# A change to a kernel

A Trainium2 kernel in raw Bass. Each change is traced through the code before it is run; then its result is given, and at the end why.

## The inputs

From the reference program:

~~~python
kernel_name = 'mk_pixart_seq_d2_seqx_r4_b3f794'
~~~

The reference program's inputs, by name, type and shape:

~~~text
x: float32 [2, 1024, 256]
cond_1024: float32 [2, 256]
ctx_1024: float32 [2, 154, 256]
L0_xcond_ln_gamma: float32 [256]
L0_xcond_ln_beta: float32 [256]
L0_xcond_Wq: float32 [256, 256]
L0_xcond_Wk: float32 [256, 256]
L0_xcond_Wv: float32 [256, 256]
L0_xcond_router_W: float32 [768, 3]
L0_xcond_router_b: float32 [3]
L0_xcond_e_w1: float32 [3, 768, 512]
L0_xcond_e_b1: float32 [3, 512]
L0_xcond_e_w2: float32 [3, 512, 256]
L0_xcond_e_b2: float32 [3, 256]
L0_xcond_gate_w1: float32 [768, 256]
L0_xcond_gate_b1: float32 [256]
L0_xcond_gate_w2: float32 [256, 256]
L0_xcond_gate_b2: float32 [256]
L0_xcond_out_w: float32 [256, 256]
L0_xcond_out_b: float32 [256]
L1_xcond_Wq: float32 [256, 256]
L1_xcond_bq: float32 [256]
L1_xcond_Wkv: float32 [256, 512]
L1_xcond_bkv: float32 [512]
L1_xcond_Wp: float32 [256, 256]
L1_xcond_bp: float32 [256]
L1_xcond_Wss_q: float32 [256, 512]
L1_xcond_bss_q: float32 [512]
L1_xcond_Wss_kv: float32 [256, 512]
L1_xcond_bss_kv: float32 [512]
~~~

## The kernel

This version passes the check below. Parts that the changes do not touch are left out, as marked.

~~~python
from contextlib import ExitStack
import concourse.bass as bass
from concourse import mybir
F32 = mybir.dt.float32
F32R = mybir.dt.float32r
ALU = mybir.AluOpType
ACT = mybir.ActivationFunctionType
AX = mybir.AxisListType
P = 128
BATCH, SEQ, D, CTX = 2, 1024, 256, 154
KC = D // P
TILE = 256
NSUB = TILE // P
# ... lines 14 to 16 left out
EXPERTS, RH = 3, 512
# ... lines 18 to 23 left out
STACK = 96
# ... lines 25 to 31 left out
SLOTS = 6
# ... lines 33 to 50 left out
def shape_constants(np):
    c = np.zeros((P, NCONST), np.float32)
    row = np.arange(P)
    c[:, C_ID:C_ID + P] = np.eye(P)
    c[:, C_HEAD] = row % 32 < DH
    c[:, C_HEAD + 1] = row % 32 >= DH
    for i in range(4):
        c[:, C_ROW + i] = (row >= 64 - TAIL + TAIL * (i % 2)) & (row < 64 + TAIL * (i % 2))
# ... lines 59 to 68 left out
def packed(np, v):
# ... lines 70 to 77 left out
    hidden = np.concatenate([v["L0_xcond_gate_w1"]] + [v["L0_xcond_e_w1"][e] for e in range(EXPERTS)], axis=1)
    second = v["L0_xcond_e_w2"].reshape(EXPERTS * RH, D)
    units = np.stack([rows(hidden[:, UCOLS * u:UCOLS * (u + 1)]) for u in range(NU)])
# ... lines 81 to 106 left out
STEPS = {
    "tensor": {
# ... lines 109 to 113 left out
        "w2": ["m"],
        "cb": ["cb"],
        "mod": ["mod"],
        "bq": ["bq"],
        "keyx": ["t"],
        "key": ["k", "v", "vt"],
        "bias2": ["m"],
        "norm": ["t"],
        "att": ["s"],
        "prob": ["p"],
        "logit": ["l"],
        "z": ["z"],
        "p": ["p"],
        "qx": ["t"],
        "query": ["q"],
        "most": ["s"],
        "row": ["m"],
        "score": ["s"],
        "value": ["v"],
        "proj": ["o"],
        "last": ["o"],
    },
    "scalar": {
        "cv": ["vT", "lt"],
        "ck": ["kT"],
        "fold": ["A"],
        "gsplit": ["h"],
        "unit": ["h"],
        "vw": ["h"],
        "vt": ["h0", "h1", "h"],
        "w2": ["h"],
        "silu": ["tc"],
        "split": ["h"],
        "keyx": ["x0", "x1"],
        "bias2": ["b"],
        "norm": ["n0", "n1"],
# ... lines 150 to 156 stand in the diff
        "xhat": ["xh"],
        "qx": ["x0", "x1"],
        "query": ["q0", "q1"],
        "row": ["h"],
        "score": ["e"],
        "raw": ["v"],
        "out": ["h"],
    },
    "vector": {
        "setup": ["zero", "fill"],
        "bias1": ["b"],
        "fold": ["VR", "RC"],
        "vw": ["l"],
        "vt": ["l"],
        "w2": ["l"],
        "cb": ["cb"],
        "silu": ["sc"],
        "group": ["b"],
        "mod": ["mod"],
        "bq": ["bq"],
        "keyn": ["var"],
        "key": ["k", "kh", "kl", "v", "vt"],
        "ln": ["var"],
# ... lines 180 to 186 stand in the diff
        "res": ["u", "x"],
        "qn": ["var", "shift"],
        "qlow": ["x0", "x1"],
        "query": ["q0", "q1"],
        "most": ["s"],
        "row": ["l"],
        "dup": ["d"],
        "sums": ["r"],
        "out": ["o"],
        "outl": ["l"],
        "proj": ["o"],
        "last": ["o"],
    },
    "gpsimd": {
        "setup2": ["fill", "ones"],
        "gsplit": ["l"],
        "unit": ["l"],
        "split": ["l"],
        "keyn": ["rstd", "xh"],
        "ln": ["rstd"],
        "norm": ["xh"],
        "prob": ["p"],
        "low": ["n"],
        "h": ["l"],
        "qn": ["rstd"],
        "sel": ["s"],
        "zero": ["h", "l0", "l1"],
        "bias": ["x"],
        "sum": ["s"],
    },
}
DELAY = {
    "tensor": {
        "norm": 1.4, "qx": 0.31, "prob": 1.4, "keyx": 0.3, "qx_last": 0.2,
# ... lines 221 to 227 stand in the diff
    "vector": {
        "fold": -0.6, "vw": 0.6, "vt": 0.6, "w2": 0.6, "att": 0.2, "route": 0.4, "logit": 1.6, "z": 1, "evac": 0.5,
        "query": 0, "most": 0.43, "row": 0.4, "proj": 2.5, "last": -0.2, "key": 0.6, "mod": 0.1, "bq": -0.3, "cb": 0,
        "res_last": -1.5, "qn_last": -1.3, "shift_last": -1.1, "qlow_last": 1, "query_last": 1.1, "most_last": 1.5,
        "row_last": 1.2, "proj_last": -10.8, "dup_last": 0.7, "sums_last": -1.6, "out_last": 1.4, "outl_last": 1.4,
    },
    "gpsimd": {
        "h": 0.6, "ln": 0.86, "qn": -0.2, "low": 0.9, "keyn": 1.2, "split": 2.1,
    },
    "sync": {
        "query": 13.4, "row": -3.6, "proj": 1.5, "last": -2.1, "key": -0.9, "place": 11.3, "query_last": 3.7,
        "row_last": -3.6, "stack_last": 1.9,
    },
}
LOOP = 2 * NU
AGAIN = TPB - 1
# ... lines 244 to 250 stand in the diff
    "score": (32, 32.1, 32.1, 32.7, 33.5, 33.7, 34.2, 34.3, 34.3, 35.4, 35.5, 35.6),
    "value": (33.88, 34.18, 35.92, 36.25), "raw": (35.5, 36.9), "sum": (35.3, 36.4), "sums": (38.1, 47.7),
    "out": (38.34, 56.69), "outl": (43.37, 97.85), "bias": 26.2, "proj": 43.6, "last": (16, 59.3), "reload": 45.3, "init": 5.2,
}
PLAN_OF = {
    0: {
        "most": (21.92, 23.13, 24.17, 24.59, 25.33, 27.11, 27.44, 28.14), "qlow": 19.3, "query": 19.9, "qn": 17.5,
        "h": 1.3, "qx": 18.7, "xhat": 18.2,
    },
    1: {
        "logit": 15.4, "z": 0.62,
    },
    3: {
        "vw": 0.9,
    },
    5: {
        "value": (33.8, 34.8, 35.8, 36),
    },
    6: {
        "init": 6.5, "score": (30.5, 30.6, 30.6, 31.3, 31.4, 31.6, 31.9, 31.9, 31.9, 32.5, 32.6, 33),
        "raw": (34.4, 34.5), "proj": 47.7, "most": (21.9, 22, 24.8, 25.8, 26.5, 27.3, 27.4, 28), "ln": 0.9,
        "value": (31.83, 31.84, 34.15, 34.75), "norm": 1.79, "stack": (16.3, 16.7, 21.5, 21.9),
    },
    7: {
        "route": 13.2, "most": (19.2, 19.2, 19.3, 19.4, 19.4, 19.6, 20.3, 20.5), "init": 5.6, "sums": (28.4, 36), "bias": 21,
        "za": -0.73, "score": (22.06, 22.59, 22.73, 23.07, 23.16, 23.16, 23.63, 23.73, 24.03, 24.23, 24.34, 24.54),
        "outl": (33.4, 33.8), "row": (19.96, 21.53), "h": 1.2, "p": 3.5, "last": (39.5, 39.7), "query": 18.06,
        "xhat": 17.7, "ln": 0.5, "value": (23.2, 23.5, 24.7, 25.8), "proj": 38, "logit": 14.9, "out": (27.3, 33.2),
        "raw": (23.1, 28.7), "qlow": 18, "qx": 17.62, "dup": (24.9, 28.7), "step": 1.96,
    },
}
# ... lines 282 to 288 stand in the diff
    "fill": (120.23, 120.27, 120.77, 120.82, 121.09, 121.76, 121.98, 127.05, 127.63, 128.86, 129.54, 129.71, 131.45, 131.47),
    "sel": 114.7, "unstack": 105, "bias2": (26.4, 26.7), "zero": 102.7,
}
def parts_of(t):
    return 2 if t == LAST else 1
def schedule():
    table = []
    def place(slot, *keys):
        for key in keys:
            table.append((slot, key))
    def plan(t, name):
        return PLAN_OF.get(t, {}).get(name, PLAN[name])
    for name in ("setup", "load", "warm"):
        place(-9, (name, 0))
    place(0, ("cv", 0), ("ck", 0), ("cv", 1))
    for name in ("ln", "silu", "group", "gsplit", "setup2", "bias1", "cb", "bq"):
        place(SETUP[name], (name, 0))
    for u in range(NU):
# ... lines 307 to 313 stand in the diff
    place(SETUP["ck"], ("ck", 1))
    for i in range(MODS):
        place(SETUP["mod"][i], ("mod", i))
    for i in range(2):
        for name in ("late", "split", "keyn", "keyx", "key", "fold"):
            place(SETUP[name][i], (name, i))
    for name in ("zero", "sel", "unstack"):
        place(SETUP[name], (name, 0))
    for i in range(2):
        place(SETUP["bias2"][i], ("bias2", i))
    for i in range(FILLS):
        place(SETUP["fill"][i], ("fill", i))
    for t in range(NT):
        at = FIRST + LOOP * t
        for u in range(NU):
            begin = at + u * plan(t, "step")
            for name in ("za", "z", "h", "p"):
                place(begin + plan(t, name), (name, t, u))
            if u == 0:
                place(begin + plan(t, "p"), ("gate", t))
            elif u % 2 == 0:
                place(begin + plan(t, "p"), ("evac", t, u // 2))
            if t == AGAIN:
# ... lines 337 to 343 stand in the diff
        if t >= PLAIN:
            place(at + plan(t, "init"), ("init", t))
        for r in range(GROUPS):
            place(at + plan(t, "stack")[r], ("stack", t, r))
        for c in range(PAIRS):
            place(at + plan(t, "most")[c], ("most", t, 2 * c), ("most", t, 2 * c + 1))
        for w in range(SCORES):
            place(at + plan(t, "score")[w], ("score", t, w))
        for g in range(GROUPS):
            place(at + plan(t, "value")[g], ("value", t, g))
        for h in range(2):
            for name in ("raw", "sum"):
                place(at + plan(t, name)[h], (name, t, h))
        for h in range(parts_of(t)):
            for name in ("row", "dup", "sums", "out", "outl"):
                place(at + plan(t, name)[h], (name, t, h))
        place(at + plan(t, "bias"), ("bias", t))
# ... lines 361 to 372 left out
    placed.sort(key=lambda item: item[0])
    return [key for _, key in placed]
INSTANCE = {
    "row": lambda t, h: t + h, "sums": lambda t, h: t + h, "dup": lambda t, h: t + h, "out": lambda t, h: t + h, "outl": lambda t, h: t + h,
    "lead": lambda t: 0,
    "vw": lambda b, u: NU * b + u, "w2": lambda u: u - 1,
    "z": lambda t, u: NU * t + u, "h": lambda t, u: NU * t + u, "p": lambda t, u: NU * t + u,
    "init": lambda t: t - PLAIN,
    "evac": lambda t, j: EXPERTS * t + j - 1, "most": lambda t, u: NSUB * PAIRS * t + u,
    "score": lambda t, w: SCORES * t + w, "value": lambda t, g: GROUPS * t + g,
    "raw": lambda t, h: 2 * t + h, "sum": lambda t, h: 2 * t + h,
}
def ring_users():
    users = [key for key in order("tensor") if key[0] in ("most", "row", "score") or key[0:2] == ("vw", 1)]
    return {key: (n % MRING, users[n - MRING] if n >= MRING else None) for n, key in enumerate(users)}
def build(nc, a, out):
    with ExitStack() as ctx:
# ... lines 390 to 469 left out
        LG = put("router_logits", [P, NSUB, EXPERTS])
        PR = put("router_probs", [P, 2, NSUB, EXPERTS])
        RT = put("router_small", [P, 3, NSUB])
        MX = put("head_maxima", [P, NSUB, HEADS])
        WSS = put("modulation_w_raw", [P, 2, KC, 2 * D], offset=at[0] + 2 * 4 * NSUB * D)
        X = put("tokens", [P, SLOTS, NSUB, D])
# ... lines 476 to 494 left out
        TB = put("hidden", [P, 2, 512])
        ACC = put("expert_sum", [P, NSUB, D])
        G = put("gate", [P, NSUB, D])
# ... lines 498 to 540 left out
        NMS, SELT, SELB, after = run(weights_at + 2 * 4 * KC * ZCOLS + 4 * ZCOLS, [
            ("max_halves", [MROWS, 2, TILE], F32R), ("head_rows_of_tails", [MROWS, PAIRS // 2, P], F32R), ("head_rows", [MROWS, PAIRS], F32R)])
# ... lines 543 to 546 left out
        XH2, KX, K1, after = run(R1, [("x_hat2", [P, 2, D], F32), ("ctx_mod_T", [P, KC, 224], F32),
                                      ("keys1", [P, KC, KCOLS], F32)])
        keep = R1 + 3 * 4 * KC * TILE
        assert after <= keep
        KMH, KML, VTM, after = run(keep, [("keys1_high", [P, KC, 2, CTX], F32R), ("keys1_low", [P, KC, 2, CTX], F32R),
                                          ("tail_values", [P, D], F32)])
# ... lines 553 to 559 left out
        XH1 = put("x_hat1", [P, NSUB, D], offset=R1 + 2 * 4 * KC * TILE)
        BP, NMH, NML, _ = run(setup_at, [("proj_bias", [P, D], F32), ("max_high", [HEADS, TILE], F32R),
                                         ("max_low", [HEADS, TILE], F32R)])
        bias_at = at[0]
        BV = put("value_bias_row", [P, D])
        PP = put("pair_rows", [KROWS, 2, CTX], F32R)
        BX = put("expert_bias", [P, 2, D], offset=bias_at)
        BX3 = put("expert_bias3", [P, D], offset=columns_at)
        steps_of = {}
        def step_sem(engine, stage):
            made = sem(f"{engine}_{stage}")
            steps_of[id(made)] = STEPS[engine][stage]
            return made
        (tensor_cv, tensor_ck, tensor_fold, tensor_vw, tensor_vt, tensor_w2, tensor_cb, tensor_mod, tensor_bq,
         tensor_keyx, tensor_key, tensor_bias2, tensor_norm, tensor_att, tensor_prob, tensor_logit, tensor_z,
         tensor_p, tensor_qx, tensor_query, tensor_most, tensor_row, tensor_score, tensor_value, tensor_proj,
         tensor_last) = (
# ... lines 577 to 588 stand in the diff
        (gpsimd_setup2, gpsimd_gsplit, gpsimd_unit, gpsimd_split, gpsimd_keyn, gpsimd_ln, gpsimd_norm,
         gpsimd_prob, gpsimd_low, gpsimd_h, gpsimd_qn, gpsimd_sel, gpsimd_zero, gpsimd_bias, gpsimd_sum) = (
            step_sem("gpsimd", s) for s in STEPS["gpsimd"])
        vector_results = sem("vector_results")
        gpsimd_part = sem("gpsimd_part")
        small_loaded = sem("small_loaded")
        fold_loaded = [sem(f"fold{u}_loaded") for u in range(1, NU)]
        gate_w_loaded = sem("gate_w_loaded")
        first_loaded = [sem(f"first{i}_loaded") for i in range(3)]
        bias_placed = sem("bias_placed")
        x_loaded = [sem(f"x_slot{i}_loaded") for i in range(SLOTS)]
        unit_loaded = [sem(f"unit_ring{i}_loaded") for i in range(URING)]
        hidden_bias_loaded = sem("hidden_bias_loaded")
        out_w_loaded = sem("out_w_loaded")
        broadcasts_loaded = sem("broadcasts_loaded")
        modulation_w_loaded = sem("modulation_w_loaded")
        kv_w_loaded = sem("kv_w_loaded")
# ... lines 606 to 621 left out
        def upto(semaphore, key, step):
            names = steps_of[id(semaphore)]
            return instance(key) * len(names) + names.index(step) + 1
# ... lines 625 to 677 left out
        def _(sp):
# ... lines 679 to 686 left out
            def load(key):
# ... lines 688 to 690 left out
                sp.dma_start(X[:, 0, :, :], tokens_of(a["x"], 0)).then_inc(x_loaded[0], 16)
# ... lines 692 to 695 left out
                for i, part in enumerate((BRH, BRL)):
                    for b in range(BATCH):
                        row = STACK + 2 + i
                        sp.dma_start(raw(VWD[row:row + 1, b, :]), raw(part[:, :])).then_inc(bias_placed, 16)
# ... lines 700 to 708 left out
                sp.dma_start(X[:, 1, :, :], tokens_of(a["x"], 1)).then_inc(x_loaded[1], 16)
# ... lines 710 to 719 left out
            def late(key):
# ... lines 721 to 728 left out
                for t in range(2, SLOTS):
                    sp.dma_start(X[:, t, :, :], tokens_of(a["x"], t)).then_inc(x_loaded[t], 16)
                sp.wait_ge(gpsimd_keyn, upto(gpsimd_keyn, ("keyn", 1), "xh"))
                sp.dma_start(BP[:, :], a["proj_b"].partition_broadcast(P)).then_inc(proj_b_loaded, 16)
            def pair_keys(key):
# ... lines 734 to 736 left out
                if b:
                    sp.wait_ge(tensor_w2, upto(tensor_w2, ("w2", NU - 1), "m"))
# ... lines 739 to 744 left out
            def stack(key):
                t, r = key[1:]
                sp.wait_ge(vector_query, upto(vector_query, ("query", t), "q1"))
                if t == LAST:
                    sp.wait_ge(tensor_p, upto(tensor_p, ("p", LAST, NU - 1), "p"))
                elif t:
                    sp.wait_ge(tensor_score, upto(tensor_score, ("score", t - 1, 3 * r + 2), "s"))
# ... lines 752 to 757 left out
            def row(key):
# ... lines 759 to 762 left out
                high, low, rows = row_source(t, h)
                for j in range(2):
                    for i, part in enumerate((high, low)):
# ... lines 766 to 777 left out
            def proj(key):
                t = key[1]
                sp.wait_ge(vector_proj, upto(vector_proj, key, "o"))
                sp.dma_start(tokens_of(out, t), X[:, t % SLOTS, :, :]).then_inc(stored, 16)
            def last(key):
                i = key[1]
                sp.wait_ge(vector_last, upto(vector_last, key, "o"))
                sp.dma_start(tokens_of(out, LAST)[:, i, :], X[:, LAST % SLOTS, i, :]).then_inc(stored, 16)
# ... lines 786 to 792 left out
                    sp.wait_ge(tensor_key, upto(tensor_key, ("key", 1), "vt"))
                sp.dma_start(WS[:, u % 2, :, :], a["units"][u, :, KC:2 * KC, :]).then_inc(again_loaded[u % 2], 16)
            def reload(key):
                t = key[1]
                sp.wait_ge(stored, 16 * (t + 1))
                sp.dma_start(X[:, t % SLOTS, :, :], tokens_of(a["x"], t + SLOTS)).then_inc(x_loaded[t % SLOTS], 16)
            parts = {"load": load, "late": late, "stack": stack, "row": row, "proj": proj, "last": last, "reload": reload, "again": again, "key": pair_keys, "unstack": unstack}
# ... lines 800 to 803 left out
        def _(act):
# ... lines 805 to 849 left out
            def w2(key):
# ... lines 851 to 853 left out
            def split(key):
# ... lines 855 to 857 left out
            def expert_bias(key):
# ... lines 859 to 866 left out
            def keyx(key):
# ... lines 868 to 877 left out
            def norm(key):
                t = key[1]
                act.wait_ge(tensor_norm, upto(tensor_norm, key, "t"))
                if t:
                    act.wait_ge(gpsimd_low, upto(gpsimd_low, ("low", t - 1), "n"))
                for m in range(KC):
                    nc.scalar.activation(NXf[:, m, :], H[:, TILE * m:TILE * m + TILE], ACT.Identity, scale=GAM[:, m:m + 1],
                                         bias=BET[:, m:m + 1]).then_inc(scalar_norm, 1)
            def low(key):
                t = key[1]
                act.wait_ge(scalar_norm, upto(scalar_norm, key, "n1"))
                if t >= 2:
                    act.wait_ge(tensor_z, upto(tensor_z, ("z", t - 2, NU - 1), "z"))
                nc.scalar.copy(NXh[:, t % 2, :, :], NXf[:, :, :]).then_inc(scalar_low, 1)
            def att(key):
                t = key[1]
                act.wait_ge(vector_att, upto(vector_att, key, "t"))
                for s in range(NSUB):
                    nc.scalar.activation(EB[:, s, :], H[:, 256 * s:256 * s + CTX], ACT.Exp, bias=SM0[:, 0, s:s + 1],
                                         accum_out=SM0[:, 1, s:s + 1]).then_inc(scalar_att, 1)
            def route(key):
                t = key[1]
                act.wait_ge(tensor_prob, upto(tensor_prob, key, "p"))
                if t >= 2:
# ... lines 902 to 914 stand in the diff
                act.wait_ge(tensor_z, upto(tensor_z, key, "z"))
                if g >= 2:
                    act.wait_ge(gpsimd_h, upto(gpsimd_h, ("h", (g - 2) // NU, (g - 2) % NU), "l"))
                elif g == 0:
                    act.wait_ge(gpsimd_gsplit, upto(gpsimd_gsplit, ("gsplit", 0), "l"))
                else:
                    act.wait_ge(vector_cb, upto(vector_cb, ("cb", 0), "cb"))
                nc.scalar.activation(TB[:, ring(t, u), :], Z[:, hidden_bank(t, u), :], ACT.Tanh, scale=0.5).then_inc(scalar_z, 1)
            def high(key):
                t, u = key[1:]
                g = NU * t + u
                act.wait_ge(vector_z, upto(vector_z, ("z", t, u), "s"))
                if g >= 2:
                    act.wait_ge(tensor_p, upto(tensor_p, ("p", (g - 2) // NU, (g - 2) % NU), "p"))
                nc.scalar.copy(SH[:, ring(t, u), :], TB[:, ring(t, u), :]).then_inc(scalar_h, 1)
            def gate(key):
                t = key[1]
                act.wait_ge(tensor_p, upto(tensor_p, ("p", t, 0), "p"))
                if t:
                    act.wait_ge(vector_res, upto(vector_res, ("res", t - 1), "u"))
                nc.scalar.activation(G[:, :, :], halves(O[:, :]), ACT.Tanh, scale=0.25).then_inc(scalar_gate, 1)
            def x_hat(key):
                t = key[1]
                act.wait_ge(vector_qn, upto(vector_qn, ("qn", t), "shift"))
                if t:
                    act.wait_ge(tensor_query, upto(tensor_query, ("query", t - 1), "q"))
                else:
                    act.wait_ge(gpsimd_keyn, upto(gpsimd_keyn, ("keyn", 1), "xh"))
                    act.wait_ge(vector_key, upto(vector_key, ("key", 1), "kl"))
                    act.wait_ge(gpsimd_split, upto(gpsimd_split, ("split", 1), "l"))
                for s in range(NSUB):
                    last = nc.scalar.activation(XH1[:, s, :], X[:, t % SLOTS, s, :], ACT.Identity, scale=RS1[:, s:s + 1],
                                                bias=SF1[:, s:s + 1])
                last.then_inc(scalar_xhat, 1)
            def qx(key):
# ... lines 950 to 954 left out
            def query(key):
# ... lines 956 to 958 left out
                if t == 0:
                    act.wait_ge(vector_bq, upto(vector_bq, ("bq", 0), "bq"))
# ... lines 961 to 966 left out
            def row(key):
# ... lines 968 to 975 left out
            def score(key):
# ... lines 977 to 979 left out
                elif t == LAST:
                    act.wait_ge(tensor_value, upto(tensor_value, ("value", NEXT, GROUPS - 1), "v"))
                elif t:
                    act.wait_ge(tensor_proj, upto(tensor_proj, ("proj", t - 1), "o"))
                act.wait_ge(tensor_score, upto(tensor_score, key, "s"))
                nc.scalar.activation(E[:, w % ERING, :], S[:, ring_of[key][0], :], ACT.Exp).then_inc(scalar_score, 1)
            def raws(key):
                t, h = key[1:]
                act.wait_ge(tensor_value, upto(tensor_value, ("value", t, 2 * h + 1), "v"))
                if t == LAST:
                    act.wait_ge(tensor_p, upto(tensor_p, ("p", LAST, NU - 1), "p"))
                elif t:
                    act.wait_ge(vector_out, upto(vector_out, ("out", t - 1, 0), "o"))
                nc.scalar.copy(raw_of(t)[:, 2 * h:2 * h + 2, :], halves(V0[:, :])).then_inc(scalar_raw, 1)
            def outs(key):
                t, h = key[1:]
                g = groups_of(t, h)
# ... lines 997 to 1003 stand in the diff
                if key[0] in parts:
                    parts[key[0]](key)
        @block.vector
        def _(dve):
            v = nc.vector
            results = Count()
            def statistics(own_sem, key, chunks, stats, mean_var, source):
                for s, rows in chunks:
                    v.bn_stats(stats[0:rows, s, :], source(s)[0:rows, :]).then_inc(vector_results, results.one())
                dve.wait_ge(vector_results, results.n)
                for s, rows in chunks:
                    v.bn_aggr(mean_var[0:rows, s, :], stats[0:rows, s, :]).then_inc(vector_results, results.one())
                dve.wait_ge(vector_results, results.n)
                v.tensor_scalar(mean_var[:, :, 1], mean_var[:, :, 1], EPS, None, ALU.add).then_inc(own_sem, 1)
            tokens = [(s, P) for s in range(NSUB)]
            def split_low(dst, full, high):
                return v.tensor_tensor(dst, full, raw(high), ALU.subtract)
# ... lines 1021 to 1055 left out
            def query_bias(key):
# ... lines 1057 to 1059 left out
                dve.wait_ge(tensor_bq, upto(tensor_bq, key, "bq"))
# ... lines 1061 to 1091 left out
            def w2(key):
# ... lines 1093 to 1096 left out
            def bias_out(key):
                dve.wait_ge(tensor_cb, upto(tensor_cb, key, "cb"))
# ... lines 1099 to 1155 left out
            def ln(key):
                t = key[1]
                dve.wait_ge(x_loaded[t % SLOTS], 16 * (t // SLOTS + 1))
                statistics(vector_ln, key, tokens, ST0, MV0, lambda s: X[:, t % SLOTS, s, :])
            def att(key):
# ... lines 1161 to 1166 left out
                v.tensor_reduce(SM0[:, 0, :], bank[:, :, 0:CTX], AX.X, ALU.max, negate=True)
                v.tensor_tensor(LG[:, :, :], bank[:, :, CTX:CTX + EXPERTS],
                                RC[:, b, :].unsqueeze(1).to_broadcast([P, NSUB, EXPERTS]), ALU.add).then_inc(vector_att, 1)
            def prob(key):
                t = key[1]
                dve.wait_ge(scalar_att, upto(scalar_att, ("att", t), "e1"))
                v.reciprocal(SM0[:, 2, :], SM0[:, 1, :]).then_inc(vector_prob, 1)
            def route(key):
                t = key[1]
                dve.wait_ge(scalar_route, upto(scalar_route, key, "pd"))
                split_low(PTl[:, t % 2, :], H[:, 0:TILE], PTh[:, t % 2, :]).then_inc(vector_route, 1)
                split_low(PTD[32:64, t % 2, :], H[32:64, TILE:2 * TILE], PTD[32:64, t % 2, :]).then_inc(vector_route, 1)
            def logit(key):
                t = key[1]
                dve.wait_ge(tensor_logit, upto(tensor_logit, key, "l"))
                dve.wait_ge(vector_att, upto(vector_att, ("att", t), "t"))
                parts_of = H[:, 0:8 * NSUB].rearrange("p (s i e) -> p i s e", i=2, e=4)
# ... lines 1184 to 1197 stand in the diff
                v.scalar_tensor_tensor(out=TB[:, ring(t, u), :], in0=TB[:, ring(t, u), :], scalar=1.0,
                                       in1=Z[:, hidden_bank(t, u), :], op0=ALU.add, op1=ALU.mult).then_inc(vector_z, 1)
# ... lines 1200 to 1206 stand in the diff
                        dve.wait_ge(vector_results, results.n)
                    for s in range(NSUB):
                        p, bias = PR[:, t % 2, s, e:e + 1], BX[:, e, :] if e < 2 else BX3[:, :]
                        if e == 0:
                            last = v.tensor_scalar(ACC[:, s, :], bias, p, None, ALU.mult)
                        else:
                            last = v.scalar_tensor_tensor(out=ACC[:, s, :], in0=bias, scalar=p, in1=ACC[:, s, :],
                                                          op0=ALU.mult, op1=ALU.add)
                    if e < EXPERTS - 1:
                        last.then_inc(vector_results, results.one())
                last.then_inc(vector_init, 1)
            def evac(key):
                t, j = key[1:]
                dve.wait_ge(tensor_p, upto(tensor_p, ("p", t, 2 * j), "p"))
# ... lines 1221 to 1227 stand in the diff
                    bank, p = O[:, D * s:D * s + D], PR[:, t % 2, s, j - 1:j]
                    if j == 1 and t < PLAIN:
                        last = v.tensor_scalar(ACC[:, s, :], bank, p, None, ALU.mult)
                    else:
                        last = v.scalar_tensor_tensor(out=ACC[:, s, :], in0=bank, scalar=p, in1=ACC[:, s, :],
                                                      op0=ALU.mult, op1=ALU.add)
                last.then_inc(vector_evac, 1)
            def res(key):
                t = key[1]
                dve.wait_ge(scalar_gate, upto(scalar_gate, ("gate", t), "g"))
                dve.wait_ge(vector_evac, upto(vector_evac, ("evac", t, EXPERTS), "o"))
                v.scalar_tensor_tensor(out=ACC[:, :, :], in0=G[:, :, :], scalar=1.0, in1=ACC[:, :, :],
                                       op0=ALU.add, op1=ALU.mult).then_inc(vector_res, 1)
                dve.wait_ge(vector_res, upto(vector_res, key, "u"))
                v.tensor_tensor(X[:, t % SLOTS, :, :], ACC[:, :, :], X[:, t % SLOTS, :, :], ALU.add).then_inc(vector_res, 1)
            def qn(key):
                t = key[1]
                dve.wait_ge(vector_res, upto(vector_res, ("res", t), "x"))
                statistics(vector_qn, key, tokens, ST1, MV1, lambda s: X[:, t % SLOTS, s, :])
            def shift(key):
                t = key[1]
                dve.wait_ge(gpsimd_qn, upto(gpsimd_qn, ("qn", t), "rstd"))
                v.scalar_tensor_tensor(out=SF1[:, :], in0=MV1[:, :, 0], scalar=-1.0, in1=RS1[:, :],
                                       op0=ALU.mult, op1=ALU.mult).then_inc(vector_qn, 1)
            def qlow(key):
                t = key[1]
                b = t // TPB
                dve.wait_ge(scalar_qx, upto(scalar_qx, ("qx", t), "x1"))
                for m in range(KC):
                    v.scalar_tensor_tensor(out=XQl[:, m, :], in0=H[:, TILE * m:TILE * m + TILE], scalar=MOD[:, m, b:b + 1],
                                           in1=raw(XQh[:, m, :]), op0=ALU.mult, op1=ALU.subtract).then_inc(vector_qlow, 1)
            def query(key):
# ... lines 1260 to 1265 left out
            def most(key):
# ... lines 1267 to 1270 left out
                v.tensor_reduce(MX[:, s, first:first + step + 1:step], S[:, ring_of[key][0], 0:2 * CTX].rearrange("p (j n) -> p j n", j=2),
                                AX.X, ALU.max).then_inc(vector_most, 1)
            def row(key):
                t, h = key[1:]
                high, low, rows = row_source(t, h)
                dve.wait_ge(scalar_row, upto(scalar_row, key, "h"))
                v.scalar_tensor_tensor(out=low, in0=S[0:rows, ring_of[key][0], 0:TILE], scalar=-1.0, in1=raw(high),
# ... lines 1278 to 1300 left out
            def outs_low(key):
                t, h = key[1:]
                g = groups_of(t, h)
                _, high, both, twice = out_tiles(t)
                dve.wait_ge(scalar_out, upto(scalar_out, key, "h"))
                v.scalar_tensor_tensor(out=both[:, g, :], in0=raw(high[:, g, :]), scalar=CN[:, C_HEAD + 1:C_HEAD + 2], in1=twice[:, g, :],
                                       op0=ALU.mult, op1=ALU.subtract).then_inc(vector_outl, 1)
            def last_add(key):
                i = key[1]
                dve.wait_ge(tensor_last, upto(tensor_last, key, "o"))
                dve.wait_ge(gpsimd_bias, upto(gpsimd_bias, ("bias", LAST), "x"))
                v.tensor_tensor(X[:, LAST % SLOTS, i, :], X[:, LAST % SLOTS, i, :], proj_bank(LAST, i),
                                ALU.subtract).then_inc(vector_last, 1)
            def proj(key):
                t = key[1]
                dve.wait_ge(tensor_proj, upto(tensor_proj, key, "o"))
                dve.wait_ge(gpsimd_bias, upto(gpsimd_bias, key, "x"))
# ... lines 1318 to 1324 stand in the diff
                if key[0] in parts:
                    parts[key[0]](key)
        @block.gpsimd
        def _(pool):
            def rstd(key, var_sem, own_sem, dst, mv):
                pool.wait_ge(var_sem, upto(var_sem, key, "var"))
                nc.gpsimd.tensor_tensor(dst, mv, HALF[:, 0:dst.shape[1]], ALU.pow).then_inc(own_sem, 1)
            def setup_values(key):
                p = nc.gpsimd
                p.memset(MV2[:, :, :], 1.0)
                for b in range(BATCH):
                    p.memset(VA[b][:, :, :], 2.0 ** -100)
                    last = p.memset(VT[b][:, :, :], 0.0)
                last.then_inc(gpsimd_setup2, 1)
                pool.wait_ge(gpsimd_setup2, 1)
                pool.wait_ge(small_loaded, 16)
                for b in range(BATCH):
# ... lines 1342 to 1354 left out
            def keyn(key):
# ... lines 1356 to 1358 left out
                if b:
                    pool.wait_ge(tensor_keyx, upto(tensor_keyx, ("keyx", b - 1), "t"))
# ... lines 1361 to 1368 left out
            def ln(key):
                rstd(key, vector_ln, gpsimd_ln, RS0[:, :], MV0[:, :, 1])
            def qn(key):
                rstd(key, vector_qn, gpsimd_qn, RS1[:, :], MV1[:, :, 1])
            def zeros(key):
                p = nc.gpsimd
                pool.wait_ge(tensor_score, upto(tensor_score, ("score", TPB - 1, SCORES - 1), "s"))
# ... lines 1376 to 1378 left out
                pool.wait_ge(tensor_prob, upto(tensor_prob, ("prob", LAST), "p"))
                pool.wait_ge(tensor_att, upto(tensor_att, ("att", LAST), "s"))
                pool.wait_ge(gpsimd_low, upto(gpsimd_low, ("low", LAST), "n"))
# ... lines 1382 to 1392 left out
            def low(key):
# ... lines 1394 to 1396 left out
            def hidden(key):
# ... lines 1398 to 1404 left out
            def norm(key):
                t = key[1]
                pool.wait_ge(gpsimd_ln, upto(gpsimd_ln, ("ln", t), "rstd"))
                if t:
                    pool.wait_ge(gpsimd_prob, upto(gpsimd_prob, ("prob", t - 1), "p"))
                else:
                    pool.wait_ge(x_loaded[0], 16)
                for s in range(NSUB):
                    last = nc.gpsimd.tensor_scalar(XH0[:, s, :], X[:, t % SLOTS, s, :], MV0[:, s, 0:1], RS0[:, s:s + 1],
                                                   ALU.subtract, ALU.mult)
                last.then_inc(gpsimd_norm, 1)
            def prob(key):
                t = key[1]
                pool.wait_ge(vector_prob, upto(vector_prob, key, "r"))
                if t:
                    pool.wait_ge(tensor_prob, upto(tensor_prob, ("prob", t - 1), "p"))
# ... lines 1421 to 1427 left out
            def split(key):
# ... lines 1429 to 1436 left out
            def projection_bias(key):
# ... lines 1438 to 1441 left out
                x = X[:, t % SLOTS, :, :]
# ... lines 1443 to 1457 left out
            parts = {"setup2": setup_values, "gsplit": gate_split, "unit": unit, "split": split, "keyn": keyn, "ln": ln, "norm": norm, "prob": prob,
                     "low": low, "h": hidden, "qn": qn, "zero": zeros, "sel": select, "bias": projection_bias, "sum": sums}
# ... lines 1460 to 1463 left out
        def _(pe):
# ... lines 1465 to 1544 left out
            def w2(key):
# ... lines 1546 to 1548 left out
                if u == 1:
                    pe.wait_ge(vector_cb, upto(vector_cb, ("cb", 0), "cb"))
                else:
                    pe.wait_ge(vector_w2, upto(vector_w2, ("w2", u - 1), "l"))
# ... lines 1553 to 1584 left out
            def keyx(key):
# ... lines 1586 to 1588 left out
                if b:
                    pe.wait_ge(scalar_keyx, upto(scalar_keyx, ("keyx", b - 1), "x1"))
# ... lines 1591 to 1595 left out
            def pair_keys(key):
                b = key[1]
                pe.wait_ge(scalar_keyx, upto(scalar_keyx, ("keyx", b), "x1"))
# ... lines 1599 to 1601 left out
                else:
                    pe.wait_ge(vector_bq, upto(vector_bq, ("bq", 0), "bq"))
# ... lines 1604 to 1610 left out
            def expert_bias(key):
                i = key[1]
                if i:
                    pe.wait_ge(scalar_bias2, upto(scalar_bias2, ("bias2", 0), "b"))
                else:
                    pe.wait_ge(vector_w2, upto(vector_w2, ("w2", NU - 1), "l"))
# ... lines 1617 to 1620 left out
            def norm(key):
                t = key[1]
                pe.wait_ge(gpsimd_norm, upto(gpsimd_norm, key, "xh"))
                if t:
                    pe.wait_ge(vector_logit, upto(vector_logit, ("logit", t - 1), "l"))
# ... lines 1626 to 1629 left out
            def att(key):
                t = key[1]
                b = t // TPB
                pe.wait_ge(scalar_norm, upto(scalar_norm, ("norm", t), "n1"))
                if t >= 2:
                    pe.wait_ge(vector_query, upto(vector_query, ("query", t - 2), "q1"))
# ... lines 1636 to 1642 left out
            def prob(key):
# ... lines 1644 to 1649 left out
            def logit(key):
                t = key[1]
                b = t // TPB
                pe.wait_ge(vector_route, upto(vector_route, ("route", t), "dl"))
                for s in range(NSUB):
                    c = slice(P * s, P * s + P)
                    mm(H[:, 8 * s:8 * s + 8], PTh[:, t % 2, c], VRC[:, b, 0, :], start=(s == 0), stop=False, skip_group_check=True)
                    mm(H[:, 8 * s:8 * s + 4], PTl[:, t % 2, c], VRC[:, b, 0, 0:4], start=False, stop=False, skip_group_check=True)
                    last = mm(H[:, 8 * s:8 * s + 4], PTD[0:STACK, t % 2, c], VRC[0:STACK, b, 1, 0:4], start=False, stop=True,
                              skip_group_check=True)
                last.then_inc(tensor_logit, 1)
# ... lines 1661 to 1668 left out
            def hidden_first(key):
                t, u = key[1:]
                g = NU * t + u
                if u == 0:
                    pe.wait_ge(gpsimd_low, upto(gpsimd_low, ("low", t), "n"))
                    pe.wait_ge(vector_route, upto(vector_route, ("route", t), "dl"))
# ... lines 1675 to 1683 left out
                if g >= 2:
                    pe.wait_ge(vector_z, upto(vector_z, ("z", (g - 2) // NU, (g - 2) % NU), "s"))
# ... lines 1686 to 1688 left out
            def hidden(key):
                t, u = key[1:]
                hidden_half(t, u, 1).then_inc(tensor_z, 1)
            def second(key):
# ... lines 1693 to 1696 left out
                if t == 0:
                    if u == 0:
                        pe.wait_ge(vector_cb, upto(vector_cb, ("cb", 0), "cb"))
                        pe.wait_ge(vector_vt, upto(vector_vt, ("vt", 1), "l"))
                        pe.wait_ge(gpsimd_gsplit, upto(gpsimd_gsplit, ("gsplit", 0), "l"))
                    else:
                        pe.wait_ge(vector_w2, upto(vector_w2, ("w2", u), "l"))
                elif u == 0:
                    pe.wait_ge(vector_evac, upto(vector_evac, ("evac", t - 1, EXPERTS), "o"))
                if u == 1:
                    pe.wait_ge(scalar_gate, upto(scalar_gate, ("gate", t), "g"))
                elif u in (3, 5):
                    pe.wait_ge(vector_evac, upto(vector_evac, ("evac", t, u // 2), "o"))
# ... lines 1710 to 1719 left out
            def qx(key):
                t = key[1]
                pe.wait_ge(scalar_xhat, upto(scalar_xhat, ("xhat", t), "xh"))
                if t + 2 < NT:
                    pe.wait_ge(scalar_norm, upto(scalar_norm, ("norm", t + 2), "n1"))
                elif t + 1 < NT:
                    pe.wait_ge(vector_logit, upto(vector_logit, ("logit", t + 1), "l"))
                else:
                    pe.wait_ge(vector_query, upto(vector_query, ("query", t - 1), "q1"))
# ... lines 1729 to 1732 left out
            def query(key):
                t = key[1]
                pe.wait_ge(vector_qlow, upto(vector_qlow, ("qlow", t), "x1"))
                if t == 0:
                    pe.wait_ge(gpsimd_split, upto(gpsimd_split, ("split", 0), "l"))
# ... lines 1738 to 1743 left out
            def ring_free(key):
                before = ring_of[key][1]
                if before is None:
                    pe.wait_ge(scalar_keyx, upto(scalar_keyx, ("keyx", 1), "x1"))
# ... lines 1748 to 1752 left out
                elif before[0] == "row":
# ... lines 1754 to 1756 left out
            def most(key):
# ... lines 1758 to 1760 left out
                if t == LAST:
                    if u == 0:
                        pe.wait_ge(last_keys_placed, 16 * (1 + KC) * GROUPS)
                        pe.wait_ge(vector_query, upto(vector_query, ("query", LAST), "q1"))
# ... lines 1765 to 1778 left out
            def row(key):
# ... lines 1780 to 1786 left out
            def score(key):
# ... lines 1788 to 1790 left out
                if t == LAST:
                    if w % (SCORES // 2) == 0:
                        pe.wait_ge(vector_row, upto(vector_row, ("row", LAST, w // (SCORES // 2)), "l"))
# ... lines 1794 to 1811 left out
            def value(key):
                t, g = key[1:]
                b = t // TPB
                pe.wait_ge(scalar_score, upto(scalar_score, ("score", t, 3 * g + 2), "e"))
                if g == 0:
# ... lines 1817 to 1820 left out
                    else:
                        pe.wait_ge(scalar_bias2, upto(scalar_bias2, ("bias2", 1), "b"))
# ... lines 1823 to 1839 left out
            def proj(key):
                t = key[1]
                pe.wait_ge(vector_outl, upto(vector_outl, ("outl", t, 0), "l"))
                if t == NEXT:
                    pe.wait_ge(scalar_query, upto(scalar_query, ("query", LAST), "q1"))
                    pe.wait_ge(vector_query, upto(vector_query, ("query", LAST), "q1"))
                if t == 0:
                    pe.wait_ge(gpsimd_split, upto(gpsimd_split, ("split", 1), "l"))
# ... lines 1848 to 1860 left out
            def fill(key):
                if key[1] == 0:
                    pe.wait_ge(vector_evac, upto(vector_evac, ("evac", LAST, EXPERTS), "o"))
                for _ in range(4):
                    mm(O[:, 0:TILE], WPh[:, 0, 0:P], WPh[:, 0, :], start=True, stop=True)
            parts = {"warm": warm_up, "fill": fill, "cv": context_v, "ck": context_k, "fold": fold, "vw": context_w, "vt": context_tail, "w2": w2, "cb": bias_out, "mod": mod, "bq": query_bias,
                     "keyx": keyx, "key": pair_keys, "bias2": expert_bias, "norm": norm, "att": att, "prob": prob, "logit": logit,
                     "za": hidden_first, "z": hidden, "p": second, "qx": qx, "query": query, "most": most, "row": row,
                     "score": score, "value": value, "proj": proj, "lead": lead, "last": last_proj}
# ... lines 1870 to 1885 left out
~~~

## The check

Each version is built for the chip and then run in the instruction-level simulator with its race detector on. The run must end, and the outputs must be finite and agree with the reference within bounds. A version can fail by a data race, a semaphore race, a deadlock, NaN or inf, wrong values, a read of memory that it has not written, or a refusal by the build. The simulator fills memory that was never written with NaN and refuses most reads of bytes that still belong to an earlier tile.

## Change 1, to the kernel above

~~~diff
--- before.py
+++ after.py
@@ -150,7 +150,7 @@
         "low": ["n"],
         "att": ["e0", "e1"],
         "route": ["pm", "pd"],
-        "logit": ["ex"],
+        "soft": ["ex"],
         "z": ["t"],
         "h": ["h"],
         "gate": ["g"],
@@ -180,7 +180,9 @@
         "att": ["t"],
         "prob": ["r"],
         "route": ["pl", "dl"],
-        "logit": ["l", "s", "prob"],
+        "logit": ["l"],
+        "top": ["s"],
+        "soft": ["prob"],
         "z": ["s"],
         "init": ["b"],
         "evac": ["o"],
@@ -221,7 +223,7 @@
     },
     "scalar": {
         "cv": -4.9, "ck": 0.3, "fold": 0.1, "vw": 0.54, "vt": 0.3, "w2": 0.6, "keyx": 0.6, "norm": 1.9, "att": 0.7,
-        "logit": 1.7, "z": 0.81, "h": 0.3, "gate": 0.4, "qx": 0.4, "query": 0.1, "row": -0.4, "score": 0.2,
+        "soft": -0.8, "z": 0.81, "h": 0.3, "gate": 0.4, "qx": 0.4, "query": 0.1, "row": -0.4, "score": 0.2,
         "out": 1.6, "xhat_last": -0.7, "qx_last": 0.2, "query_last": 0.2, "row_last": 0.5, "score_last": 0,
         "raw_last": 0.1, "out_last": 1.54,
     },
@@ -244,7 +246,7 @@
 FIRST = 5
 PLAN = {
     "dup": (37.2, 49.2), "za": -0.4, "step": 1.99, "z": 0.38, "h": 1.5, "p": 3.3, "again": -6.4, "vw": -38.8,
-    "ln": 0.2, "norm": 1.6, "low": 6.6, "att": 7.9, "prob": 9.1, "route": 12.3, "logit": 14.4, "res": 17.4,
+    "ln": 0.2, "norm": 1.6, "low": 6.6, "att": 7.9, "prob": 9.1, "route": 12.3, "logit": 14.4, "top": 17, "soft": 18.6, "res": 17.4,
     "qn": 18.4, "shift": 18.5, "xhat": 19.3, "qx": 19.54, "qlow": 20.1, "query": 20.7,
     "most": (22.11, 22.29, 23.89, 24.92, 26.01, 26.34, 27.35, 28.05), "row": (29.2, 30.6),
     "stack": (15.3, 16.8, 20.9, 23.1),
@@ -282,7 +284,7 @@
 SETUP = {
     "vw": (1.6, 3, 3.8, 4.5, 6.1, 7.7, 8.2), "vt": (0.8, 2, 2.9, 3.9, 7.1, 9.1, 10.7),
     "unit": (0.99, 2.23, 3.75, 4.08, 9.23, 9.4, 9.94), "w2": (7.4, 10.3, 11.1, 13, 14.2, 17.9), "norm": -0.3,
-    "low": 1.7, "att": 2, "prob": 2.8, "route": 3.8, "logit": 4.75, "cb": 4.3, "bq": 12.2, "split": (8.74, 13.12),
+    "low": 1.7, "att": 2, "prob": 2.8, "route": 3.8, "logit": 4.75, "top": 6.4, "soft": 7.25, "cb": 4.3, "bq": 12.2, "split": (8.74, 13.12),
     "keyn": (11.4, 12.5), "keyx": (12.4, 13.8), "key": (13.4, 17.8), "mod": (9.2, 9.6, 10.3, 10.6), "ck": 10.8,
     "fold": (0.6, 12), "late": (6.6, 14.9), "ln": -6.8, "silu": -0, "group": 1.1, "gsplit": 5.6, "setup2": -12,
     "bias1": -7.9,
@@ -307,7 +309,7 @@
         place(SETUP["unit"][u], ("unit", u))
         place(SETUP["vw"][u], ("vw", 0, u))
         place(SETUP["vt"][u], ("vt", u))
-    for name in ("norm", "low", "att", "prob", "route", "logit"):
+    for name in ("norm", "low", "att", "prob", "route", "logit", "top", "soft"):
         place(SETUP[name], (name, 0))
     for u in range(1, NU):
         place(SETUP["w2"][u - 1], ("w2", u))
@@ -337,7 +339,7 @@
                 place(begin + plan(t, "again"), ("again", u))
                 place(begin + plan(t, "vw"), ("vw", 1, u))
         if t:
-            for name in ("ln", "norm", "low", "att", "prob", "route", "logit"):
+            for name in ("ln", "norm", "low", "att", "prob", "route", "logit", "top", "soft"):
                 place(at - LOOP + plan(t, name), (name, t))
         for name in ("res", "qn", "shift", "xhat", "qx", "qlow", "query"):
             place(at + plan(t, name), (name, t))
@@ -577,12 +579,12 @@
             step_sem("tensor", s) for s in STEPS["tensor"])
         (scalar_cv, scalar_ck, scalar_fold, scalar_gsplit, scalar_unit, scalar_vw, scalar_vt, scalar_w2,
          scalar_silu, scalar_split, scalar_keyx, scalar_bias2, scalar_norm, scalar_low, scalar_att,
-         scalar_route, scalar_logit, scalar_z, scalar_h, scalar_gate, scalar_xhat, scalar_qx, scalar_query,
+         scalar_route, scalar_soft, scalar_z, scalar_h, scalar_gate, scalar_xhat, scalar_qx, scalar_query,
          scalar_row, scalar_score, scalar_raw, scalar_out) = (
             step_sem("scalar", s) for s in STEPS["scalar"])
         (vector_setup, vector_bias1, vector_fold, vector_vw, vector_vt, vector_w2, vector_cb, vector_silu,
          vector_group, vector_mod, vector_bq, vector_keyn, vector_key, vector_ln, vector_att, vector_prob,
-         vector_route, vector_logit, vector_z, vector_init, vector_evac, vector_res, vector_qn, vector_qlow,
+         vector_route, vector_logit, vector_top, vector_soft, vector_z, vector_init, vector_evac, vector_res, vector_qn, vector_qlow,
          vector_query, vector_most, vector_row, vector_dup, vector_sums, vector_out, vector_outl, vector_proj,
          vector_last) = (
             step_sem("vector", s) for s in STEPS["vector"])
@@ -902,13 +904,13 @@
                     act.wait_ge(tensor_z, upto(tensor_z, ("z", t - 2, NU - 1), "z"))
                 nc.scalar.copy(PTh[:, t % 2, :], H[:, 0:TILE]).then_inc(scalar_route, 1)
                 nc.scalar.copy(PTD[0:STACK, t % 2, :], H[0:STACK, TILE:2 * TILE]).then_inc(scalar_route, 1)
-            def logit(key):
-                t = key[1]
-                act.wait_ge(vector_logit, upto(vector_logit, key, "s"))
+            def soft(key):
+                t = key[1]
+                act.wait_ge(vector_top, upto(vector_top, ("top", t), "s"))
                 for s in range(NSUB):
                     last = nc.scalar.activation(PR[:, t % 2, s, :], LG[:, s, :], ACT.Exp, bias=RT[:, 0, s:s + 1],
                                                 accum_out=RT[:, 1, s:s + 1])
-                last.then_inc(scalar_logit, 1)
+                last.then_inc(scalar_soft, 1)
             def hidden(key):
                 t, u = key[1:]
                 g = NU * t + u
@@ -997,7 +999,7 @@
                 act.wait_ge(vector_out, upto(vector_out, key, "o"))
                 nc.scalar.copy(out_tiles(t)[1][:, g, :], out_tiles(t)[3][:, g, :]).then_inc(scalar_out, 1)
             parts = {"setup": setup, "silu": silu, "cv": context_v, "ck": context_k, "fold": fold, "gsplit": gate_split, "unit": unit, "vw": context_w, "vt": context_tail,
-                     "w2": w2, "split": split, "bias2": expert_bias, "keyx": keyx, "norm": norm, "low": low, "att": att, "route": route, "logit": logit,
+                     "w2": w2, "split": split, "bias2": expert_bias, "keyx": keyx, "norm": norm, "low": low, "att": att, "route": route, "soft": soft,
                      "z": hidden, "h": high, "gate": gate, "xhat": x_hat, "qx": qx, "query": query, "row": row,
                      "score": score, "raw": raws, "out": outs}
             for key in order("scalar"):
@@ -1184,14 +1186,20 @@
                 v.tensor_tensor(LG[:, :, :], LG[:, :, :], parts_of[:, 1, :, 0:EXPERTS], ALU.add).then_inc(vector_results, results.one())
                 dve.wait_ge(vector_results, results.n)
                 v.tensor_tensor(LG[:, :, :], LG[:, :, :], parts_of[:, 0, :, 0:EXPERTS], ALU.add).then_inc(vector_logit, 1)
-                dve.wait_ge(vector_logit, upto(vector_logit, key, "l"))
-                v.tensor_reduce(RT[:, 0, :], LG[:, :, :], AX.X, ALU.max, negate=True).then_inc(vector_logit, 1)
-                dve.wait_ge(scalar_logit, upto(scalar_logit, key, "ex"))
+            def top(key):
+                t = key[1]
+                dve.wait_ge(vector_logit, upto(vector_logit, ("logit", t), "l"))
+                if t:
+                    dve.wait_ge(scalar_soft, upto(scalar_soft, ("soft", t - 1), "ex"))
+                v.tensor_reduce(RT[:, 0, :], LG[:, :, :], AX.X, ALU.max, negate=True).then_inc(vector_top, 1)
+            def soft(key):
+                t = key[1]
+                dve.wait_ge(scalar_soft, upto(scalar_soft, key, "ex"))
                 v.reciprocal(RT[:, 2, :], RT[:, 1, :]).then_inc(vector_results, results.one())
                 dve.wait_ge(vector_results, results.n)
                 for s in range(NSUB):
                     last = v.tensor_scalar(PR[:, t % 2, s, :], PR[:, t % 2, s, :], RT[:, 2, s:s + 1], None, ALU.mult)
-                last.then_inc(vector_logit, 1)
+                last.then_inc(vector_soft, 1)
             def hidden(key):
                 t, u = key[1:]
                 dve.wait_ge(scalar_z, upto(scalar_z, key, "t"))
@@ -1200,7 +1208,7 @@
             def init(key):
                 t = key[1]
                 dve.wait_ge(scalar_bias2, upto(scalar_bias2, ("bias2", 1), "b"))
-                dve.wait_ge(vector_logit, upto(vector_logit, ("logit", t), "prob"))
+                dve.wait_ge(vector_soft, upto(vector_soft, ("soft", t), "prob"))
                 dve.wait_ge(vector_res, upto(vector_res, ("res", t - 1), "x"))
                 for e in range(EXPERTS):
                     if e:
@@ -1221,7 +1229,7 @@
                 if j == 1 and t >= PLAIN:
                     dve.wait_ge(vector_init, upto(vector_init, ("init", t), "b"))
                 elif j == 1:
-                    dve.wait_ge(vector_logit, upto(vector_logit, ("logit", t), "prob"))
+                    dve.wait_ge(vector_soft, upto(vector_soft, ("soft", t), "prob"))
                 else:
                     dve.wait_ge(vector_evac, upto(vector_evac, ("evac", t, j - 1), "o"))
                 for s in range(NSUB):
@@ -1318,7 +1326,7 @@
                 v.tensor_tensor(X[:, t % SLOTS, :, :], X[:, t % SLOTS, :, :], halves((H if t == NEXT else V0)[:, :]), ALU.subtract).then_inc(vector_proj, 1)
             parts = {"setup": setup, "bias1": hidden_bias, "silu": silu, "group": groups, "fold": fold,
                      "vw": context_w, "vt": context_tail, "w2": w2, "cb": bias_out, "mod": mod, "bq": query_bias, "keyn": keyn, "key": pair_keys, "ln": ln,
-                     "att": att, "prob": prob, "route": route, "logit": logit, "z": hidden, "init": init, "evac": evac,
+                     "att": att, "prob": prob, "route": route, "logit": logit, "top": top, "soft": soft, "z": hidden, "init": init, "evac": evac,
                      "res": res, "qn": qn, "shift": shift, "qlow": qlow, "query": query, "most": most, "row": row, "dup": dup, "outl": outs_low, "sums": sums,
                      "out": outs, "proj": proj, "last": last_add}
             for key in order("vector"):
~~~

### Trace

1. Hunks in diff order.
 - STEPS scalar: "logit" becomes "soft": ["ex"]. STEPS vector: the three-step "logit" becomes "logit" ["l"], "top" ["s"], "soft" ["prob"].
 - DELAY scalar: "logit" 1.7 becomes "soft" -0.8.
 - PLAN and SETUP: slots for top (17; 6.4) and soft (18.6; 7.25). The two place loops gain both names.
 - Semaphore tuples: scalar_soft, vector_top, vector_soft.
 - ScalarE block: `soft` replaces `logit`, touching LG, PR, RT[:,0] and RT[:,1].
 - VectorE block: `logit` splits into three functions. `init` and `evac` wait on vector_soft. Both parts dictionaries change.

2. Names and counts. The scalar tuple reads "route, soft, z" and the vector tuple "route, logit, top, soft, z", both in STEPS order, so each name gets its own steps. Every new semaphore has one step per tile, so `upto` gives t+1, with one increment per tile: top(0) brings vector_top to 1, top(3) to 4, top(7) to 8. vector_logit now also counts 1 to 8, from one increment of "l". Printed users ask only for "l": `upto(vector_logit, ("logit", t - 1), "l")` in PE norm, ("logit", t + 1) in qx, and ("logit", t) in VectorE's new top. INSTANCE has no entry for the new names, just as it had none for logit. Whether an unseen line still asks for "prob" of vector_logit is not printed.

3. Geometry. SETUP["vw"] has 7 entries, so NU is 7 and LOOP is 14. There are 2*1024/256 = 8 tiles, so LAST is 7. Tile t has at = 5 + 14t, and its router stages for t >= 1 sit at 5 + 14(t-1) plus the plan. VectorE adds 1.6 to logit and nothing to top or soft; ScalarE puts soft at 18.6 - 0.8 = 17.8.

4. Can VectorE meet top before its own logit, which would hang on `dve.wait_ge(vector_logit, ...)`?
 - t = 0: logit 4.75 + 1.6 = 6.35, top 6.4.
 - Middle tile, t = 4: logit 14.4 + 1.6 = 16.0, top 17.
 - t = 7: 14.9 + 1.6 = 16.5, top 17.
 - t = 1 has plan 15.4, giving 5 + 15.4 + 1.6 = 22.0 against top's 5 + 17 = 22.
 The last is a tie. In double precision 5 + 15.4 rounds to the double of 20.4 (the half-way case goes to the even mantissa), slightly under 20.4. Adding 1.6 lands 1.3e-15 below 22, where the spacing is 3.6e-15, so it rounds to exactly 22.0. `placed.sort(key=lambda item: item[0])` compares only the slot and is stable, and the place loop lists "logit" before "top". The building of `placed` is left out, but with table order kept logit(1) goes first.

5. Is soft after top and before its users on VectorE? Soft is at 18.6, top at 17; for t = 0, 7.25 against 6.4. The first evac of tile t, j = 1, comes at 14 + 2*1.99 + 3.3 + 0.5 = 21.78 in the same base, after 18.6. `init` comes at 14 + 5.2 = 19.2, also after (tiles 6 and 7 are later still). For t = 0 evac is at 12.78, after 7.25. No self-wait arises.

6. Does a cycle run through ScalarE? Take offsets from at(t): VectorE top 3.0, soft 4.6; ScalarE soft 3.8.
 - ScalarE ahead of soft: h(t,1) at 1.99 + 1.5 + 0.3 = 3.79 needs vector z(t,1) at 3.37, ahead of vector soft.
 - gate(t) at 3.7 needs vector_res(t-1) "u", at 17.4 - 14 = 3.4, and PE's p(t,0), which needs evac(t-1,3) at 15.74 - 14 = 1.74. All precede 4.6.
 - VectorE between top and soft: z(t,1) 3.37, res(t-1) 3.4, proj(t-3) 4.1, qn(t-1) 4.4, shift(t-1) 4.5. Shift needs GpSimd qn at 4.2, behind GpSimd h(t,1) at 4.09, which needs scalar h at 3.79. Scalar soft itself needs only top at 3.0, so nothing here waits back on vector soft.
 - xhat(0) at 18.2, offset 4.2, needs shift(0) at 4.5, still ahead of vector soft, and it sits after scalar soft.

7. The same for set-up. ScalarE soft(0) is at 6.45. Before it, scalar z(0,0) at 5 + 0.38 + 0.81 = 6.19 waits gsplit on GpSimd, not vector soft. VectorE: z(0,0) 6.38, top 6.4, vw(0,4) 6.7, soft 7.25. vw(0,4) may need scalar vw at 6.64, behind scalar soft at 6.45, which needs only top at 6.4. Every edge listed here points backward in slots. In tile 3, scalar vw(1,1) at 50.43 and vector vw(1,1) at 50.49 precede scalar soft 50.8 and vector soft 51.6, in order.

8. LG reuse. Could att(t+1) overwrite LG while ScalarE's Exp still reads LG of tile t? The old logit block held VectorE until "ex". Now vector soft(t), at 18.6, holds `dve.wait_ge(scalar_soft, upto(scalar_soft, key, "ex"))`, and att(t+1) follows at 14 + 7.9 + 0.2 = 22.1. For t = 0: 7.25 against 13.1. For t = 6: 93.6 against 97.1. scalar_soft rises on the second Exp; the Trainium skill states ScalarE is strict FIFO, and the NSUB = 2 activations issue in order. LG is covered.

9. RT.
 - Plane 0: top(t) overwrites what Exp(t-1) used as bias; the new `upto(scalar_soft, ("soft", t - 1), "ex")` covers it directly.
 - Plane 1: Exp(t) writes accum_out after vector_top(t). The reciprocal of tile t-1 finished earlier, behind `dve.wait_ge(vector_results, results.n)`, so its read is done.
 - Plane 2: the reciprocal is followed by that results wait before `tensor_scalar` uses it; the Trainium skill warns that the drain does not make a same-engine read after write safe, and here a semaphore does. Top's read of LG after logit's add has its own wait on "l". Tile t-1's multiplies are known finished before tile t's reciprocal, because VectorE itself waits "prob" of vector_soft(t-1) in `init` or evac j = 1 of tile t-1.

10. PR has two slots. Exp(t) writes PR[:, t % 2], last used by evac(t-2,3). That evac is at 15.74 from at(t-2); top(t) is at 31 from there, and between them evac(t-1,1) waits on later results. Scalar soft waits for top(t), so the old readers are past. The new readers, `init` and evac j = 1, wait "prob" of vector_soft(t), raised after the last multiply; j = 2, 3 chain through vector_evac.

11. Shared results counter. `results.one()` is called as blocks are emitted, and each block waits for its own total before leaving off or carries only increments from VectorE. The reordering leaves one producer queue, and no wait gets a substitute increment from another engine.

12. PSUM and operands. The H reads end in logit, and PE norm(t+1) still waits "l" after the last of them. Top and soft touch only SBUF, and no instruction or operand shape is new. Two added semaphores bring the printed sets to about 105 stage semaphores plus the loads.

13. Weighing: no certain fault was met. The closest spots are the tie at t = 1, settled by the stable sort, and the riskiest access, att(t+1) writing LG behind Exp(t), closed by the scalar_soft wait in vector soft. The residual risk is in unprinted lines. The forecast is that it passes.

Verdict before the run: it passes the check (chance of passing: 88 in 100).

### Result

The version passed the check. It also gave the right result on a Trainium2 chip.

## Why change 1 passed

A near version deadlocked:

~~~text
DeadlockException: Deadlock detected!
simulate(): machine quiescent with 35 timeline(s) still parked — deadlock:
  core 0 I-1760: parked on SemWait { wait: SyncWait { sync_type: semaphore, id: 143, ant_name: Some("scalar_z"), wait_mode: sem_ge_imm, wait_value: Some(1), wait_reg: None }, receive_overhead_ns: 7 }
  core 0 I-233: parked on SemWait { wait: SyncWait { sync_type: semaphore, id: 190, ant_name: Some("gpsimd_unit"), wait_mode: sem_ge_imm, wait_value: Some(5), wait_reg: None }, receive_overhead_ns: 0 }
[cut]
~~~

From that version to this one:

~~~diff
--- before.py
+++ after.py
@@ -285,5 +285,5 @@
     "vw": (1.6, 3, 3.8, 4.5, 6.1, 7.7, 8.2), "vt": (0.8, 2, 2.9, 3.9, 7.1, 9.1, 10.7),
     "unit": (0.99, 2.23, 3.75, 4.08, 9.23, 9.4, 9.94), "w2": (7.4, 10.3, 11.1, 13, 14.2, 17.9), "norm": -0.3,
-    "low": 1.7, "att": 2, "prob": 2.8, "route": 3.8, "logit": 4.75, "top": 6.4, "soft": 6.45, "cb": 4.3, "bq": 12.2, "split": (8.74, 13.12),
+    "low": 1.7, "att": 2, "prob": 2.8, "route": 3.8, "logit": 4.75, "top": 6.4, "soft": 7.25, "cb": 4.3, "bq": 12.2, "split": (8.74, 13.12),
     "keyn": (11.4, 12.5), "keyx": (12.4, 13.8), "key": (13.4, 17.8), "mod": (9.2, 9.6, 10.3, 10.6), "ck": 10.8,
     "fold": (0.6, 12), "late": (6.6, 14.9), "ln": -6.8, "silu": -0, "group": 1.1, "gsplit": 5.6, "setup2": -12,
~~~

The deciding place is set-up. On VectorE, z(0,0) is at 5 + 0.38 + 1 = 6.38, just ahead of top(0) at 6.4, and it holds the queue with `dve.wait_ge(scalar_z, upto(scalar_z, key, "t"))`. ScalarE must therefore reach z(0,0), at 5 + 0.38 + 0.81 = 6.19, before its own soft(0), which waits `upto(vector_top, ("top", t), "s")`.

Here soft(0) is at 7.25 - 0.8 = 6.45, behind 6.19, so scalar z runs, vector z runs, then top, then soft.

With `"soft": 6.45` it fell at 5.65. ScalarE then stood in soft(0) waiting for top(0), behind vector z(0,0), which waited for scalar z(0,0), queued behind soft(0). That matches the message's `scalar_z` wait for 1. The engine is not named, so VectorE's z(0,0) is the likely instruction; the `gpsimd_unit` wait for 5 is likely downstream.

Before the change VectorE did the reduction inside logit(0), at 4.75 + 1.6 = 6.35, ahead of 6.38, with ScalarE at 4.75 + 1.7 = 6.45. The deciding rule is that each engine issues its keys in sorted slot order (`placed.sort(key=lambda item: item[0])`) and a wait holds that engine's queue.

The trace in hindsight. The forecast was right. Step 7 decided it: it lists scalar z(0,0) at 6.19, scalar soft(0) at 6.45, vector z(0,0) at 6.38 and top at 6.4, the order that breaks in the near version. It leaves unsaid that vector z(0,0) waits on scalar z(0,0). Step 13 ranks the t = 1 tie as closest instead.

Step 10's "waits on later results" is loose; the printed link is PE's `upto(vector_evac, ("evac", t - 1, EXPERTS), "o")` before p(t,0). Its line on evac j = 1 is loose too: for t >= PLAIN that evac waits vector_init, and reaches "prob" through `init`.

Steps 2, 4, 6 and 7 rested partly on left-out lines: other vector_logit users, how `placed` is built, what GpSimd h waits for, and what vw waits for. The pass settles these for the simulator, as does the chip result for that run.

To carry over. When a stage is split into handoffs between two engines with hand-set slots, list both queues around each new wait, set-up tile included, and check that nothing queued before the producer needs something queued behind the waiting consumer.
